# A change to a kernel

A Trainium2 kernel in raw Bass. Each change is traced through the code before it is run; then its result is given, and at the end why.

## The inputs

The reference program's inputs, by name, type and shape:

~~~text
x: float32 [2, 256, 256]
ctx_1024: float32 [2, 4096, 256]
mask_1x1xSxS2_bk1: bool [1, 1, 256, 4096]
L0_xattn_w_q: float32 [256, 256]
L0_xattn_b_q: float32 [256]
L0_xattn_w_k: float32 [256, 256]
L0_xattn_b_k: float32 [256]
L0_xattn_w_v: float32 [256, 256]
L0_xattn_b_v: float32 [256]
L0_xattn_w_o: float32 [256, 256]
L0_xattn_b_o: float32 [256]
L0_attn_Wq: float32 [256, 256]
L0_attn_Wk: float32 [256, 256]
L0_attn_Wv: float32 [512, 256]
L0_attn_Wg: float32 [512, 256]
L0_attn_Wo: float32 [256, 512]
L0_attn_gnorm_w: float32 [128]
L0_ffn_gate_w: float32 [256, 8]
L0_ffn_gate_b: float32 [8]
L0_ffn_expert_w: float32 [8, 256, 256]
L0_ffn_expert_b: float32 [8, 256]
~~~

## The kernel

This version passes the check below. Parts that the changes do not touch are left out, as marked.

~~~python
from contextlib import ExitStack, contextmanager
import numpy as np
import concourse.bass as bass
from concourse import mybir
F32 = mybir.dt.float32
BF16 = mybir.dt.bfloat16
I32 = mybir.dt.int32
U8 = mybir.dt.uint8
U16 = mybir.dt.uint16
ALU = mybir.AluOpType
ACT = mybir.ActivationFunctionType
AXX = mybir.AxisListType.X
AXXY = mybir.AxisListType.XY
P = 128
NB = 2
NQ = 256
D = 256
NKEY = 4096
NBLK = NKEY // P
NH, DK = 16, 16
QT = NQ // P
TT = NB * QT
KIN = D // P
KB = 7
CH = KB * P
HC = CH // 2
G = 4
NG = NH // G
STAGES = NB * NG
E1 = DK + 1
PADV = 32
VROW = NH * E1 + PADV - E1
NCH = 5
W0_OWN = NBLK - KB * (NCH - 1)
FIRST = NBLK - KB
EARLY, LATE = FIRST * P, (KB - 1) * P
K_PART = (0, 1, 2, 0, 1, 0)
Q_PART = (0, 0, 0, 1, 1, 2)
NPROD = len(K_PART)
MROW = NPROD * DK
KROWS = MROW + 3
HF = P // DK
HIDDEN = -1e30
FLOOR_NEG = 1e20
ALL_HIDDEN = QT * (P // 2) * 257
RH, RDK, RDV = 4, 64, 128
# ... lines 47 to 52 stand in the diff
NT = STAGES * TILES
# ... lines 54 to 60 stand in the diff
def tile_steps():
    out = []
    for m in range(NT):
        st, i = divmod(m, TILES)
        if m < FIRST_TILES:
            out.append(-1)
        elif st == 1:
            out.append((m - FIRST_TILES) // 2)
        else:
            out.append(KB * (st - 1) - 4 + KB * i // TILES)
    return out
TILE_STEP = tile_steps()
TILES_AT = {n: [m for m in range(NT) if TILE_STEP[m] == n] for n in range(-1, NU)}
LAST_TILE = [TILE_STEP[st * TILES + TILES - 1] for st in range(STAGES)]
ROWS_AT = {LAST_TILE[st] + 2: st for st in range(1, STAGES)}
# ... lines 76 to 82 left out
A0, QB, S0, OB, XB = 0, 2, 4, 6, 7
XB_USES = [("rows", 0)]
for n_ in range(NU):
    XB_USES += [("out", OUT_AT[n_])] if n_ in OUT_AT else []
    XB_USES += [("rows", ROWS_AT[n_])] if n_ in ROWS_AT else []
# ... lines 88 to 91 left out
PER = {"k_ready": 8, "k_hi": 4, "k_rest": 4, "k_taken": 4, "k_mid": 4, "k_cut": 4, "v_ready": NVP + 2, "v_evac": NVP + 2,
# ... lines 93 to 114 left out
class Chunk:
    def __init__(self, sems, it, loop):
        self.sems, self.it, self.loop = sems, it, loop
# ... lines 118 to 123 left out
    def key(self, name, n):
        if self.loop:
            return self.at(name, n + 1)
        return self.at(name, n) if n else (self.sems["first_" + name], 1)
    def pair(self, kind, n):
        return A0 + 2 * (self.ring_at[kind, n] % 2)
    def key_banks(self, n):
        return S0 if n in (1, 2) and not self.loop else self.pair("k", n)
    def value_bank(self, n):
        return (S0 if self.loop else OB) + n % 2
def build(nc, a):
    with ExitStack() as ctx:
        def sb(name, shape, dt=F32):
            return ctx.enter_context(nc.sbuf_tensor(name, shape, dt))
        def sem(name):
            return ctx.enter_context(nc.semaphore(name))
# ... lines 140 to 146 stand in the diff
        xnT = sb("xnT", [P, KIN, TT * P])
        wq = sb("wq", [P, KIN, D])
        wk = sb("wk", [P, KIN, D])
        wv = sb("wv", [P, KIN, D])
        wo = sb("wo", [P, KIN, D])
        bq = sb("bq", [P, KIN])
        bq4 = sb("bq4", [P, KIN])
        bk = sb("bk", [P, KIN])
        bv = sb("bv", [P, KIN])
        bo_row = sb("bo_row", [P, D])
        w_late = sb("w_late", [P, KIN * (2 * D + 2 * NV) + (NV // P) * D])
        gn = sb("gn", [P, 1])
        rope = sb("rope", [P, 2, QT, RDK // 2])
        decay = sb("decay", [P, RH, 3 * P])
        w_gate = sb("w_gate", [P, KIN, NE])
# ... lines 162 to 181 left out
        mask_all = sb("mask_all", [P, QT, NKEY], U8)
        mask_room = mask_all[:, :, :].rearrange("p t k -> p (t k)").bitcast(F32)
        x1 = mask_room[:, 0:TT * D].rearrange("p (t c) -> p t c", t=TT)
        x2 = mask_room[:, TT * D:2 * TT * D].rearrange("p (t c) -> p t c", t=TT)
        ctxT = sb("ctxT", [P, NB, KIN, CH])
        mask_q0 = sb("mask_q0", [P, QT, P], U8)
        mask_k0 = sb("mask_k0", [P, NQ], U8)
        hide_q0 = sb("hide_q0", [P, QT, P], BF16)
        hide_k0 = sb("hide_k0", [P, NQ], BF16)
        k_full = sb("k_full", [P, 2, CH])
        kpart = sb("kpart", [P, KIN, 3, CH], BF16)
        kstack = sb("kstack", [P, NB, NH, CH], BF16)
        qstack = sb("qstack", [P, NH, NB, NQ], BF16)
        vals = sb("vals", [P, NB, KB, VROW])
# ... lines 196 to 205 left out
        acc = sb("acc", [P, STAGES, TILES, E1])
# ... lines 207 to 221 left out
        q_rest = prob[:, :, :].rearrange("p a b -> p (a b)")[:, 0:KIN * TT * P].rearrange("p (n q) -> p n q", n=NB * KIN)
        w_ret = w_late[:, 0:KIN * (2 * D + 2 * NV)].rearrange("p (c n) -> p c n", c=KIN)
        w_reto = w_late[:, KIN * (2 * D + 2 * NV):].rearrange("p (c n) -> p c n", c=NV // P)
        half = NKEY // 4
# ... lines 226 to 228 left out
        shown_late = w_late[:, 0:LATE].bitcast(BF16).rearrange("p (t k) -> p t k", t=QT)
        hidden_early = w_late[:, LATE:LATE + EARLY // 4].bitcast(BF16)
        unread = w_late[:, LATE + EARLY // 4:LATE + EARLY].bitcast(BF16)
        hide_q = w_late[:, 0:CH].bitcast(BF16).rearrange("p (t k) -> p t k", t=QT)
        hide_k = w_late[:, CH:2 * CH].bitcast(BF16).rearrange("p (t q) -> p t q", t=KB)
        mask_q = w_late[:, 2 * CH:2 * CH + CH // 2].bitcast(U8).rearrange("p (t k) -> p t k", t=QT)
        mask_k = w_late[:, 2 * CH + CH // 2:3 * CH].bitcast(U8).rearrange("p (t q) -> p t q", t=KB)
        ctx_room = ctxT[:, :, :, :].rearrange("p b f k -> p (b f k)")
        w_exp = [ctx_room[:, 0:NE * D].rearrange("p (e n) -> p e n", e=NE),
                 kpart_room[:, 0:2 * NE * D].bitcast(F32).rearrange("p (e n) -> p e n", e=NE)]
        late0 = kstack[:, 0, :, :].rearrange("p h k -> p (h k)").bitcast(F32)
        late1 = kstack[:, 1, :, :].rearrange("p h k -> p (h k)").bitcast(F32)
        late2 = vals[:, :, :, :].rearrange("p b k e -> p (b k e)")
        v_tok = late0[:, 0:TT * NV].rearrange("p (t c) -> p t c", t=TT)
        gated = late0[:, TT * NV:2 * TT * NV].rearrange("p (t c) -> p t c", t=TT)
        tanh_g = late0[:, 4096:5120].rearrange("p (t c) -> p t c", t=2)
        attn = late0[:, 5120:5120 + 2 * 384].rearrange("p (r c) -> p r c", r=2)
        ropes = late0[:, 5888:6912].rearrange("p (t c) -> p t c", t=2)
        qkT = late1[:, 0:4 * TT * P].rearrange("p (f t) -> p f t", f=4)
        yT = late1[:, 2048:4096].rearrange("p (f t) -> p f t", f=4)
        qk_rot = late1[:, 4096:5120].rearrange("p (t c) -> p t c", t=2)
        squares = late1[:, 5120:6144].rearrange("p (t c) -> p t c", t=2)
        at_tok = late2[:, 0:TT * D].rearrange("p (t c) -> p t c", t=TT)
# ... lines 252 to 258 stand in the diff
            proj_ready v_taken tanh_ready rope_read rope_ready gated_ready att_ready att_done ret_ready
            sq_ready y_ready side_ready side_taken neg_max exp_ready w_ready pair_ready pair_read
            dve_post out_written settled windows_added""".split()
        s = {n: sem(n) for n in names}
        q_stacked = [sem(f"q_stacked{n}") for n in range(NB * KIN)]
        mask_loaded = [sem(f"mask_loaded{t}") for t in range(QT)]
        only = Chunk({n: sem(n) for n in [*PER, *("first_k_" + n for n in ("hi", "taken", "mid", "cut"))]}, 0, False)
        loop_sems = {n: sem(f"loop_{n}") for n in PER}
        block = ctx.enter_context(nc.Block())
        def settle(eng):
            eng.sem_inc(s["settled"], 1)
        @contextmanager
        def each_window(eng, count):
            with eng.Fori(0, NCH) as it:
                with eng.If(it < count):
# ... lines 274 to 278 left out
            return eng.value_load(all_fast[0:1, 0:1], min_val=0, max_val=1)
        @block.sync
        def _(sp):
            def load_x(b, loaded):
                tiles = slice(QT * b, QT * b + QT)
                sp.dma_start(x_in[:, tiles, :], a["x"][b * NQ:(b + 1) * NQ, :].rearrange("(t p) c -> p t c", p=P)).then_inc(loaded, 16)
            load_x(0, s["x_loaded"])
            sp.dma_start(wk[:, :, :], a["wk"].rearrange("(c p) n -> p c n", p=P)).then_inc(s["wk_loaded"], 16)
            def load_ctx(b, keys, loaded):
                sp.dma_start(ctxT[:, b, :, keys], a["ctxT"][b, :, FIRST * P + keys.start:FIRST * P + keys.stop].rearrange("(f p) k -> p f k", p=P)
                             ).then_inc(loaded, 16)
            load_ctx(0, slice(0, HC), s["ctx_half"])
            load_ctx(0, slice(HC, CH), only["ctx_loaded0"])
            sp.dma_start(wq[:, :, :], a["wq"].rearrange("(c p) n -> p c n", p=P)).then_inc(s["wq_loaded"], 16)
            load_x(1, s["x_second"])
# ... lines 294 to 302 stand in the diff
                    sp.wait_ge(*c.key(("k_hi", "k_mid", "k_cut")[part], n))
                    for i in range(NPROD):
                        if K_PART[i] == part:
                            sp.dma_start(kstack[i:MROW:NPROD, b, f * HF:(f + 1) * HF, :], kpart[:, f, part, :]).then_inc(c[f"k_stacked{n}"], 16)
            def stack_queries(n, ready):
                b, f = divmod(n, KIN)
                for part, (name, value) in enumerate(ready):
                    if name:
                        sp.wait_ge(s[name], value)
                        for i in range(NPROD):
                            if Q_PART[i] == part:
                                sp.dma_start(qstack[i:MROW:NPROD, f * HF:(f + 1) * HF, b, :], qparts[f][:, part, b * NQ:(b + 1) * NQ]
                                             ).then_inc(q_stacked[n], 16)
            def load_rows(c, st):
                b, g = divmod(st, NG)
                sp.wait_ge(*c.at("mrows_ready", st + 1))
                sp.dma_start(qstack[MROW:KROWS, G * g:G * g + G, b, :], mrows[:, st % 2, :]).then_inc(c[f"mrows_loaded{st % 2}"], 16)
            def late_weights():
                sp.dma_start(w_ret[:, :, :], a["w_ret"].rearrange("(c p) n -> p c n", p=P)).then_inc(s["late_loaded"], 16)
                sp.dma_start(w_reto[:, :, :], a["w_reto"].rearrange("(c p) n -> p c n", p=P)).then_inc(s["late_loaded"], 16)
            def late_constants():
                sp.dma_start(bo_row[:, :], a["bo"].rearrange("(a n) -> a n", a=1).to_broadcast([P, D])).then_inc(s["w_loaded"], 16)
                sp.dma_start(wo[:, :, :], a["wo"].rearrange("(c p) n -> p c n", p=P)).then_inc(s["wo_loaded"], 16)
                sp.dma_start(bv[:, :], a["bv"]).then_inc(s["wo_loaded"], 16)
                sp.dma_start(w_gate[:, :, :], a["w_gate"].rearrange("(c p) n -> p c n", p=P)).then_inc(s["late_loaded"], 16)
                sp.dma_start(b_exp[:, :], a["b_exp"]).then_inc(s["late_loaded"], 16)
                sp.dma_start(rope[:, :, :, :], a["rope"]).then_inc(s["late_loaded"], 16)
                sp.dma_start(decay[:, :, :], a["decay"]).then_inc(s["late_loaded"], 16)
                sp.dma_start(gn[:, :], a["gn"].rearrange("(p a) -> p a", a=1)).then_inc(s["late_loaded"], 16)
                sp.dma_start(gb_row[:, :], a["gb"].rearrange("(a n) -> a n", a=1).to_broadcast([P, NE])).then_inc(s["late_loaded"], 16)
            def late_experts():
                sp.dma_start(w_exp[0], a["w_exp"][:, 0:P, :].rearrange("e p n -> p e n")).then_inc(s["late_loaded"], 16)
                sp.dma_start(w_exp[1], a["w_exp"][:, P:2 * P, :].rearrange("e p n -> p e n")).then_inc(s["late_loaded"], 16)
            def write_out():
                for t in range(TT):
                    sp.wait_ge(s["pair_read"], NE * (t + 1))
                    sp.dma_start(a["out"][t * P:(t + 1) * P, :], x_in[:, t, :]).then_inc(s["out_written"], 16)
                sp.wait_ge(s["out_written"], 16 * TT)
            stack_keys(only, 0)
            stack_queries(0, ((None, 0), ("q0_mid", 1), ("q0_cut", 1)))
# ... lines 343 to 354 stand in the diff
                late_constants()
                load_rows(only, 3)
                load_rows(only, 4)
                sp.wait_ge(*only.key("k_taken", 3))
                sp.wait_ge(*only.at("v_evac", NVP + 2))
                sp.wait_ge(*only.at("k_stacked2", 96))
                sp.wait_ge(*only.at("k_stacked3", 96))
                late_experts()
                for st in range(5, STAGES):
# ... lines 364 to 369 stand in the diff
                with each_window(sp, count) as c:
                    loops_done(sp, c.it)
                    settle(sp)
                    first = sp.value_load(chunk_list[0:1, bass.ds(c.it, 1)], min_val=0, max_val=NBLK - KB)
                    for b in range(NB):
                        sp.dma_start(ctxT[:, b, :, :], a["ctxT"][b, :, bass.ds(first * P, CH)].rearrange("(f p) k -> p f k", p=P)
                                     ).then_inc(c[f"ctx_loaded{b}"], 16)
                    sp.dma_start(mask_q, a["mask"][:, bass.ds(first * P, CH)].rearrange("(t p) k -> p t k", p=P)
                                 ).then_inc(c["masks_loaded"], 16)
                    sp.dma_start(mask_k, a["maskT"][bass.ds(first * P, CH), :].rearrange("(t p) q -> p t q", p=P)
                                 ).then_inc(c["masks_loaded"], 16)
                    for n in range(NB * KIN):
                        stack_keys(c, n)
                    for st in range(STAGES):
                        load_rows(c, st)
                    settle(sp)
                loops_done(sp, count)
                settle(sp)
                late_weights()
                late_constants()
                late_experts()
# ... lines 391 to 407 stand in the diff
                pool.wait_ge(*c.key("k_taken", n))
                if c.loop:
                    settle(pool)
                if n >= 2:
                    pool.wait_ge(*c.at(f"k_stacked{n - 2}", 96))
                    if c.loop:
                        settle(pool)
                pool.tensor_copy(kpart[:, f, 0, :], full).then_inc(c["k_hi"], 1)
                pool.wait_ge(*c.key("k_hi", n))
                if c.loop:
                    settle(pool)
                pool.tensor_tensor(full, full, kpart[:, f, 0, :], ALU.subtract).then_inc(c["k_rest"], 1)
                pool.wait_ge(*c.key("k_rest", n))
                if c.loop:
                    settle(pool)
                pool.tensor_copy(kpart[:, f, 1, :], full).then_inc(c["k_mid"], 1)
                pool.wait_ge(*c.key("k_mid", n))
                if c.loop:
                    settle(pool)
                pool.tensor_tensor(kpart[:, f, 2, :], full, kpart[:, f, 1, :], ALU.subtract).then_inc(c["k_cut"], 1)
            def queries_cut(n):
                b, f = divmod(n, KIN)
                full, part = q_rest[:, n, :], qparts[f][:, :, b * NQ:(b + 1) * NQ]
                pool.wait_ge(s["q_taken"], n)
                pool.tensor_copy(part[:, 0, :], full).then_inc(s["q_hi"], 1)
                pool.wait_ge(s["q_hi"], n)
                pool.tensor_tensor(full, full, part[:, 0, :], ALU.subtract).then_inc(s["q_rested"], 1)
                pool.wait_ge(s["q_rested"], n)
                pool.tensor_copy(part[:, 1, :], full).then_inc(s["q_mid"], 1)
                pool.wait_ge(s["q_mid"], n)
# ... lines 438 to 443 stand in the diff
            def hide_all(c):
                pool.tensor_copy(pad[:, :], pads[:, bass.ds(c.it, 1)]).then_inc(c["pad_taken"], 1)
                pool.wait_ge(*c.at("pad_taken", 1))
                settle(pool)
                pool.wait_ge(*c.at("masks_loaded", 32))
                settle(pool)
                for kt in range(KB):
                    keys = slice(kt * P, (kt + 1) * P)
                    if kt < W0_OWN:
                        pool.tensor_scalar(hide_q[:, :, keys], mask_q[:, :, keys], HIDDEN, None, ALU.mult)
                        ins = pool.tensor_scalar(hide_k[:, kt, :], mask_k[:, kt, :], HIDDEN, None, ALU.mult)
                    else:
                        pool.tensor_scalar(hide_q[:, :, keys], mask_q[:, :, keys], pad[:, 0:1], HIDDEN, ALU.add, ALU.mult)
                        ins = pool.tensor_scalar(hide_k[:, kt, :], mask_k[:, kt, :], pad[:, 0:1], HIDDEN, ALU.add, ALU.mult)
                ins.then_inc(c["hide_ready"], 1)
            def stream_and_bias():
                pool.wait_ge(s["w_loaded"], 16)
                pool.wait_ge(s["x_loaded"], 16)
                pool.wait_ge(s["x_second"], 16)
                pool.wait_ge(q_stacked[0], 96)
                pool.wait_ge(q_stacked[2], 96)
# ... lines 465 to 474 stand in the diff
                with each_window(pool, count) as c:
                    hide_all(c)
                    for n in range(NB * KIN):
                        keys_cut(c, n)
                    for st in range(STAGES):
                        pool.wait_ge(*c.at("alpha_ready", st + 1))
                        settle(pool)
                        pool.tensor_tensor(acc[:, st, :, :], acc[:, st, :, :],
                                           alpha[:, st % 4, :].unsqueeze(2).to_broadcast([P, TILES, E1]), ALU.mult).then_inc(c["scaled"], 1)
                    settle(pool)
                stream_and_bias()
        @block.tensor
        def _(pe):
# ... lines 488 to 494 stand in the diff
                    pe.wait_ge(s["ident_ready"], 16)
                else:
                    pe.wait_ge(*only.key("k_taken", 1))
                for t in range(QT):
                    pe.wait_ge(s["xn_ready"], QT * b + t + 1)
                    for f in range(KIN):
                        mm = pe.transpose(bank[:, S0, f * NQ + t * P:f * NQ + (t + 1) * P], xn[:, QT * b + t, f * P:(f + 1) * P], ident[:, :])
                mm.then_inc(s["xnT_ready"], 1)
            def queries(n):
                b, f = divmod(n, KIN)
                if n == 0:
                    pe.wait_ge(s["wq_loaded"], 16)
                pe.wait_ge(s["xnT_evac"], b + 1)
                out = bank[:, S0 + 1, f * NQ:(f + 1) * NQ] if b else bank[:, QB + f, 0:NQ]
# ... lines 509 to 512 left out
            def release(c, kind, n):
                if kind == "k":
                    return c.key("k_taken", n)
# ... lines 516 to 525 left out
            def keys_half(c, n, h):
                b, f = divmod(n, KIN)
# ... lines 528 to 548 left out
            def values(c, n):
                if n == 0:
                    pe.wait_ge(s["wv_loaded"], 16)
# ... lines 552 to 557 left out
            def max_tile(c, m):
                st, i = divmod(m, TILES)
                b, g = divmod(st, NG)
                qt, j = divmod(i, G)
# ... lines 562 to 566 left out
                if m == 0:
                    pe.wait_ge(s["ident_ready"], 16 + 1)
# ... lines 569 to 572 left out
                    else:
                        pe.wait_ge(s["hide_first"], 2)
                pair = take_pair(c, "m", m)
                h = G * g + j
                for half_ in range(2):
                    out = bank[:, pair + half_, 0:HC]
                    hides = c.loop or half_ == 0
                    mm = pe.matmul(out, qstack[0:MROW, h, b, qt * P:(qt + 1) * P], kstack[0:MROW, b, h, half_ * HC:(half_ + 1) * HC],
# ... lines 581 to 583 left out
                    elif half_ == 0:
                        pe.matmul(out[:, 0:P], identb[:, :], hide_q0[:, qt, :], start=False, stop=True, skip_group_check=True)
                mm.then_inc(c["max_ready"], 1)
            def take_last_bank(c, kind, st):
                n = XB_AT[kind, st]
                if n:
# ... lines 590 to 592 left out
                    pe.wait_ge(*c.at("mrows_ready" if kind == "rows" else "combined", st + 1))
            def turn_rows(c, st):
                pe.wait_ge(*c.at("max_cut", st + 1))
                take_last_bank(c, "rows", st)
# ... lines 597 to 606 left out
            def scores(c, u, jj):
                st, kt = divmod(u, KB)
                b, g = divmod(st, NG)
# ... lines 610 to 616 left out
                else:
                    pe.wait_ge(*c.key("k_taken", 2))
                out = bank[:, S0 + jj, :]
                hides = c.loop or kt == 0
                for hh in range(2):
                    h = G * g + 2 * jj + hh
                    mm = pe.matmul(out[:, hh * NQ:(hh + 1) * NQ], kstack[0:KROWS, b, h, kt * P:(kt + 1) * P], qstack[0:KROWS, h, b, :],
                                   start=(hh == 0 or not hides), stop=not hides, skip_group_check=True)
                if hides:
                    hidden = hide_k[:, kt, :] if c.loop else hide_k0[:, :]
                    mm = pe.matmul(out, identb[:, :], hidden.unsqueeze(1).to_broadcast([P, 2, NQ]),
                                   start=False, stop=True, skip_group_check=True)
                mm.then_inc(c["score_ready"], 1)
            def weighted(c, u):
                st, kt = divmod(u, KB)
                b, g = divmod(st, NG)
                if kt == 0 and st:
                    pe.wait_ge(*c.at("outT_ready", st))
                pe.wait_ge(*c.at("prob_ready", 2 * u + 2))
                for j in range(G):
                    e = (G * g + j) * E1
                    mm = pe.matmul(bank[32 * j:32 * j + PADV, OB, 0:NQ], vals[:, b, kt, e:e + PADV],
                                   prob[:, (2 * u + j // 2) % PROBS, (j % 2) * NQ:(j % 2 + 1) * NQ], start=(kt == 0), stop=(kt == KB - 1),
# ... lines 640 to 650 stand in the diff
                    scores(c, n, 0)
                    if tiles:
                        max_tile(c, tiles.pop(0))
                    scores(c, n, 1)
                    for m in tiles:
                        max_tile(c, m)
                    if n in LATER and not c.loop:
                        kind, i = LATER[n]
                        (keys if kind == "k" else later_values)(c, i)
                    if n:
                        if n == NU // NB + 1:
                            pe.wait_ge(*c.at("v_evac", NVP + 2))
                        weighted(c, n - 1)
                    if n in OUT_AT:
                        turn_outputs(c, OUT_AT[n])
# ... lines 666 to 694 left out
            def attention_out(t):
                pe.wait_ge(s["wo_loaded"], 32)
# ... lines 697 to 706 left out
            def tail_of_all():
# ... lines 708 to 718 left out
                pe.wait_ge(s["late_loaded"], 16 * 10)
# ... lines 720 to 736 left out
                def ret_scores(r):
                    b, h = divmod(r, RH)
# ... lines 739 to 750 left out
                def ret_values(r):
                    b, h = divmod(r, RH)
# ... lines 753 to 809 left out
                for r in range(RH + 2, NB * RH):
                    ret_scores(r)
                    ret_values(r - 1)
                ret_values(NB * RH - 1)
# ... lines 814 to 816 left out
                pe.wait_ge(s["att_done"], NB * RH)
# ... lines 818 to 849 left out
            def odd_late():
                pe.wait_ge(s["odd_ready"], 1)
                shown = shown_late.rearrange("p t k -> p (t k)")
                for i in range(2 * LATE // ODD_LATE):
                    pe.matmul(bank[0:1, OB, 0:ODD_LATE], signs[:, 0:1], shown[:, i * ODD_LATE:(i + 1) * ODD_LATE],
                              start=(i == 0), stop=(i == 2 * LATE // ODD_LATE - 1), skip_group_check=True)
            def odd_early():
                pe.wait_ge(s["odd_ready"], 2)
                for i in range(EARLY // 2 // ODD_EARLY):
                    pe.matmul(bank[0:1, OB, ODD_LATE:ODD_ALL], signs[:, 1:2], hidden_early[:, i * ODD_EARLY:(i + 1) * ODD_EARLY],
                              start=(i == 0), stop=(i == EARLY // 2 // ODD_EARLY - 1), skip_group_check=True)
                pe.wait_ge(s["early_summed"], 2)
                pe.matmul(bank[0:1, OB, ODD_ALL:ODD_ALL + 2], minus[:, :], early_sums[:, :], start=True, stop=True,
                          skip_group_check=True).then_inc(s["odd_summed"], 1)
            pe.wait_ge(s["wk_loaded"], 16)
            keys(only, 0)
            turn_first(0)
            queries(0)
            queries(1)
# ... lines 869 to 874 stand in the diff
            values(only, 3)
            max_tile(only, 2)
            turn_first(1)
            max_tile(only, 3)
            queries(2)
            max_tile(only, 4)
            queries(3)
            max_tile(only, 5)
            pe.wait_ge(*only.at("v_evac", NVP))
            odd_late()
            max_tile(only, 6)
            odd_early()
            max_tile(only, 7)
            keys_half(only, 2, 0)
            turn_rows(only, 0)
# ... lines 890 to 901 left out
            with pe.If(fast < 1):
                pe.wait_ge(s["seen_ready"], 1)
                pe.matmul(bank[0:1, XB, 0:NBLK], ones[:, 0:1], flags[:, :], start=True, stop=True).then_inc(s["seen_summed"], 1)
                pe.wait_ge(s["pad_ready"], 1)
                pe.matmul(bank[:, OB, 0:NCH], ones[0:1, :], pad_row[:, :], start=True, stop=True).then_inc(s["pad_spread"], 1)
# ... lines 907 to 909 left out
                with each_window(pe, count) as c:
                    for n in range(NB * KIN):
# ... lines 912 to 922 left out
                settle(pe)
                turn_at(0)
                turn_at(1)
                attention_out(0)
                attention_out(1)
                tail_of_all()
        @block.scalar
        def _(act):
            act.dma_start(ident[:, :], a["ident"]).then_inc(s["ident_ready"], 16)
            act.dma_start(bk[:, :], a["bk"]).then_inc(s["bias_loaded"], 16)
            act.dma_start(bq[:, :], a["bq"]).then_inc(s["bias_loaded"], 16)
            act.dma_start(mask_q0[:, :, :], a["mask"][:, FIRST * P:(FIRST + 1) * P].rearrange("(t p) k -> p t k", p=P)).then_inc(s["first_masks"], 16)
            act.dma_start(mask_k0[:, :], a["maskT"][FIRST * P:(FIRST + 1) * P, :]).then_inc(s["first_masks"], 16)
            act.wait_ge(s["ident_ready"], 16)
            act.copy(identb[:, :], ident[:, :]).then_inc(s["ident_ready"], 1)
# ... lines 938 to 946 stand in the diff
            def queries_high():
                act.wait_ge(s["q_ready"], 1)
                act.activation(qparts[0][:, 0, 0:NQ], bank[:, QB, 0:NQ], ACT.Identity, bias=bq4[:, 0:1]).then_inc(s["q0_hi"], 1)
                act.wait_ge(s["q0_hi"], 1)
                for i in range(NPROD):
                    if Q_PART[i] == 0:
                        act.dma_start(qstack[i:MROW:NPROD, 0:HF, 0, :], qparts[0][:, 0, 0:NQ]).then_inc(q_stacked[0], 16)
            def queries_out(n):
                b, f = divmod(n, KIN)
                act.wait_ge(s["q_ready"], 4 if b else n + 1)
                src = bank[:, S0 + 1, f * NQ:(f + 1) * NQ] if b else bank[:, QB + f, 0:NQ]
                act.activation(q_rest[:, n, :], src, ACT.Identity, bias=bq4[:, f:f + 1]).then_inc(s["q_taken"], 1)
            def keys_half_out(c, n, h):
                f = n % KIN
                act.wait_ge(*c.at("k_ready", 2 * n + h + 1))
                if c.loop:
                    settle(act)
                if n >= 2 and h == 0:
                    act.wait_ge(*c.key("k_cut", n - 2))
# ... lines 966 to 968 left out
                if h:
                    ins.then_inc(c["k_taken"], 1)
# ... lines 971 to 975 left out
            def values_out(c, n):
# ... lines 977 to 983 left out
                act.copy(vals[:, b, blocks[0]:blocks[0] + nk, 0:NH * E1].rearrange("p k (h e) -> p k h e", e=E1)[:, :, :, 0:DK],
                         src[:, 0:nk * D].rearrange("p (k h d) -> p k h d", k=nk, h=NH)).then_inc(c["v_evac"], 1)
# ... lines 986 to 1005 left out
            def exps(c, n):
                u, jj = divmod(n, 2)
# ... lines 1008 to 1012 left out
                if n == 0:
                    act.wait_ge(s["q0_cut"], 1)
                    act.wait_ge(s["q_cut"], 3)
                act.activation(prob[:, n % PROBS, :], bank[:, S0 + jj, :], ACT.Exp).then_inc(c["prob_ready"], 1)
            def steps(c):
                for n in range(NU):
# ... lines 1019 to 1029 left out
                    if n == AT_TURNED + 1 and not c.loop:
                        act.wait_ge(s["wo_loaded"], 32)
# ... lines 1032 to 1035 left out
            def take_turn(kind, t, out, src, **how):
                assert TURNS[len(takes)] == (kind, t)
                act.wait_ge(s["turned"], len(takes) + 1)
                act.activation(out, src, ACT.Identity if "bias" in how else ACT.Copy, **how).then_inc(s["turn_taken"], 1)
# ... lines 1040 to 1046 left out
            def tail_of_all():
# ... lines 1048 to 1050 left out
                def gate(t):
# ... lines 1052 to 1054 left out
                    act.activation(tanh_g[:, t % 2, :], bank[:, 4, :], ACT.Tanh, scale=0.5).then_inc(s["tanh_ready"], 1)
# ... lines 1056 to 1064 left out
                def take_y(t):
                    take_turn("y", t, yT[:, :, t * P:(t + 1) * P], bank[:, TB, :].rearrange("p (f q) -> p f q", f=4), scale=gn[:, 0:1])
# ... lines 1067 to 1088 left out
                act.wait_ge(s["late_loaded"], 16 * 10)
# ... lines 1090 to 1096 left out
                gate_exp(1)
                take_weights(0)
                take_y(2)
                take_y(3)
                take_weights(1)
                take_xn("n3", 2)
                take_xn("n3", 3)
                gate_exp(2)
                gate_exp(3)
                take_weights(2)
                take_weights(3)
            for h in range(2):
                act.wait_ge(*only.at("k_ready", h + 1))
                act.activation(kpart[:, 0, 0, h * HC:(h + 1) * HC], bank[:, only.key_banks(0) + h, 0:HC], ACT.Identity,
                               bias=bk[:, 0:1]).then_inc(only["first_k_hi"] if h else s["k_half"], 1)
# ... lines 1112 to 1119 stand in the diff
            queries_out(2)
            queries_out(3)
            for t, n in enumerate((EARLY, EARLY // 2)):
                act.wait_ge(mask_loaded[t], 16)
                act.activation(unread[:, t * EARLY:t * EARLY + n], mask_all[:, t, 0:n], ACT.Copy, accum_out=early_sums[:, t:t + 1]).then_inc(s["early_summed"], 1)
            act.wait_ge(s["odd_summed"], 1)
            act.activation(odd_row[:, 0:ODD_ALL + 2], bank[0:1, OB, 0:ODD_ALL + 2], ACT.Copy, accum_out=any_odd[:, :]).then_inc(s["odd_counted"], 1)
            act.wait_ge(s["odd_counted"], 1)
            act.activation(all_fast[:, :], any_odd[:, :], ACT.Relu, scale=-1.0, bias=limit[:, :]).then_inc(s["fast_ready"], 1)
            keys_half_out(only, 2, 0)
            rows_out(only, 0)
            act.wait_ge(*only.at("mrows_ready", 1))
            act.dma_start(qstack[MROW:KROWS, 0:G, 0, :], mrows[:, 0, :]).then_inc(only["mrows_loaded0"], 16)
            keys_half_out(only, 2, 1)
# ... lines 1134 to 1138 left out
            with act.If(fast < 1):
# ... lines 1140 to 1143 left out
                with each_window(act, count) as c:
                    for n in range(NB * KIN):
# ... lines 1146 to 1154 left out
                act.wait_ge(s["wo_loaded"], 32)
# ... lines 1156 to 1159 left out
        def _(dve):
# ... lines 1161 to 1180 left out
            def normalize(which, src, tiles, done, between=(), scale=1.0):
# ... lines 1182 to 1184 left out
                if scale == 1.0:
                    then(which, dve.tensor_scalar(nw[:, 0, 0:m], moments[:, t0:t0 + m, 1], EPS, None, ALU.add))
                else:
                    then(which, dve.tensor_scalar(nw[:, 0, 0:m], moments[:, t0:t0 + m, 1], scale ** -2, EPS * scale ** -2, ALU.mult, ALU.add))
# ... lines 1189 to 1197 left out
            def first_layernorm(b):
                tiles = range(QT * b, QT * b + QT)
                dve.wait_ge(s["x_second" if b else "x_loaded"], 16)
                for t in tiles:
                    pre(dve.bn_stats(stats[:, t, :], x_in[:, t, :]), t == tiles[-1])
                normalize("dve_pre", x_in, tiles, "xn_ready", scale=DK ** -0.5)
# ... lines 1204 to 1206 left out
            for h in range(2):
                part = slice(h * HC, (h + 1) * HC)
                if h:
                    dve.wait_ge(*only.key("k_hi", 0))
# ... lines 1211 to 1214 left out
            dve.wait_ge(*only.key("k_taken", 0))
            dve.tensor_copy(kpart[:, 0, 1, :], rest).then_inc(only["first_k_mid"], 1)
            dve.wait_ge(*only.key("k_mid", 0))
            dve.tensor_tensor(kpart[:, 0, 2, :], rest, kpart[:, 0, 1, :], ALU.subtract).then_inc(only["first_k_cut"], 1)
            part = qparts[0][:, :, 0:NQ]
            dve.wait_ge(s["q0_hi"], 1)
            dve.scalar_tensor_tensor(q_rest[:, 0, :], bank[:, QB, 0:NQ], bq4[:, 0:1], part[:, 0, :], ALU.add, ALU.subtract).then_inc(s["q0_taken"], 1)
            dve.wait_ge(s["q0_taken"], 1)
            dve.tensor_copy(part[:, 1, :], q_rest[:, 0, :]).then_inc(s["q0_mid"], 1)
            dve.wait_ge(s["q0_mid"], 1)
            dve.tensor_tensor(part[:, 2, :], q_rest[:, 0, :], part[:, 1, :], ALU.subtract).then_inc(s["q0_cut"], 1)
            first_layernorm(1)
            def start_again():
                dve.wait_ge(*only.key("k_taken", 2))
                dve.wait_ge(*only.key("k_cut", 1))
                dve.wait_ge(s["q_cut"], 3)
                dve.wait_ge(*only.at("v_evac", NVP))
                dve.wait_ge(*only.at("ctx_loaded1", 16))
                dve.wait_ge(*only.at("mrows_loaded0", 16))
                for n in range(KIN):
# ... lines 1235 to 1241 stand in the diff
                pre(dve.memset(wnd[:, :, :], 1.0))
                dve.sem_inc(s["windows_added"], 1)
            def list_windows():
                pre(dve.tensor_tensor(sums, mask_all[:, 0, :].bitcast(U16), mask_all[:, 1, :].bitcast(U16), ALU.add))
                pairs_ = sums.rearrange("p (c two k) -> p c two k", c=NBLK, two=2)
                pre(dve.tensor_tensor(sums2.rearrange("p (c k) -> p c k", c=NBLK), pairs_[:, :, 0, :], pairs_[:, :, 1, :], ALU.add))
                quads = sums2.rearrange("p (c two k) -> p c two k", c=NBLK, two=2)
                pre(dve.tensor_tensor(sums3.rearrange("p (c k) -> p c k", c=NBLK), quads[:, :, 0, :], quads[:, :, 1, :], ALU.add))
                pre(dve.tensor_reduce(blocks[:, :], sums3.rearrange("p (c k) -> p c k", c=NBLK), AXX, ALU.add))
                dve.tensor_scalar(flags[:, :], blocks[:, :], ALL_HIDDEN - 0.5, None, ALU.is_lt).then_inc(s["seen_ready"], 1)
                dve.wait_ge(s["index_loaded"], 16)
                pre(dve.tensor_scalar(code[:, 0, :], index[:, :], float(KB), float(W0_OWN + 1 - KB), ALU.mult, ALU.add))
                pre(dve.tensor_scalar(code[:, 1, :], code[:, 0, :], 1.0, None, ALU.max))
                starts = code[:, 1, :]
                dve.wait_ge(s["seen_summed"], 1)
# ... lines 1257 to 1264 left out
                dve.scalar_tensor_tensor(pad_row[:, :], index[:, :], wnd[:, 11, 1:2], wnd[:, 7, 0:1].to_broadcast([1, NCH]),
# ... lines 1266 to 1277 left out
            def take_maximum(c, m):
                st, i = divmod(m, TILES)
# ... lines 1280 to 1305 left out
            def combine(c, st):
                src = bank[:, XB, 0:NQ].rearrange("p (i e) -> p i e", e=PADV)[:, :, 0:E1]
# ... lines 1308 to 1332 left out
            def attention_tokens(b):
                groups = slice(b * NG, (b + 1) * NG)
                post(dve.reciprocal(rsum[:, groups, :], acc[:, groups, :, DK]))
                for qt in range(QT):
                    av = acc[:, groups, qt * G:(qt + 1) * G, 0:DK]
                    rv = rsum[:, groups, qt * G:(qt + 1) * G].unsqueeze(3).to_broadcast([P, NG, G, DK])
# ... lines 1339 to 1345 left out
            def tail_of_all():
                attention_tokens(1)
                dve.wait_ge(s["late_loaded"], 16 * 10)
                HP = 2 * RH
                def rope_products(t):
                    dve.wait_ge(s["proj_ready"], 3 * t + 1)
                    qk = bank[:, 2, :].rearrange("p (h e) -> p h e", e=RDK // 2)
                    co, si = (rope[:, i, t % 2, :].unsqueeze(1).to_broadcast([P, 2 * HP, RDK // 2]) for i in (0, 1))
# ... lines 1354 to 1415 left out
                def gate_weights(b):
                    both = slice(QT * b, QT * b + QT)
                    def wide(i):
                        return gw1[:, i, :].unsqueeze(2).to_broadcast([P, QT, NE])
# ... lines 1420 to 1488 left out
def _shape_constants():
# ... lines 1490 to 1498 left out
    decay = np.where(diff >= 0, gamma[None, :, None] ** np.maximum(diff, 0), 0.0) * RDK ** -0.5
    return {"ident": np.eye(P, dtype=np.float32), "index": np.arange(NCH, dtype=np.float32)[None, :],
            "rope": rope, "decay": decay.astype(np.float32)}
def by_head(w):
    return w.reshape(KIN, HF, DK, *w.shape[1:]).swapaxes(1, 2).reshape(w.shape)
def kernel(**inputs):
# ... lines 1505 to 1507 left out
    mask = np.ascontiguousarray(g["mask_1x1xSxS2_bk1"].reshape(NQ, NKEY))
    arrays = {
        "x": g["x"].reshape(NB * NQ, D),
# ... lines 1511 to 1524 left out
    args["kscr"] = nc.dram_tensor("kscr", (NB, KIN, 3, P, CH), BF16, kind="Internal").ap()
    args["qscr"] = nc.dram_tensor("qscr", (KIN, 3, P, TT * P), BF16, kind="Internal").ap()
    args["mscr"] = nc.dram_tensor("mscr", (STAGES, 3 * G, NQ), BF16, kind="Internal").ap()
    args["out"] = nc.dram_tensor("out_x", (NB * NQ, D), F32, kind="ExternalOutput").ap()
    build(nc, args)
    r = run(nc, [{f"in_{k}": v for k, v in arrays.items()}], core_ids=[0])
    return r.results[0]["out_x"].reshape(NB, NQ, D)
~~~

## The check

Each version is built for the chip and then run in the instruction-level simulator with its race detector on. The run must end, and the outputs must be finite and agree with the reference within bounds. A version can fail by a data race, a semaphore race, a deadlock, NaN or inf, wrong values, a read of memory that it has not written, or a refusal by the build. The simulator fills memory that was never written with NaN and refuses most reads of bytes that still belong to an earlier tile.

## Change 1, to the kernel above

~~~diff
--- before.py
+++ after.py
@@ -47,6 +47,7 @@
 NV = RH * RDV
 NE = 8
 EPS = 1e-5
+TWO_ONES = 1.0 + 0x3F80 / 2 ** 23
 RSQRT_MAGIC = float(0x5F3759DF)
 NEWTON = 3
 TILES = QT * G
@@ -54,7 +55,7 @@
 NU = STAGES * KB
 NVP = 4
 PROBS = 6
-WARM_UP = 14
+WARM_UP, KEEP_WARM = 12, 8
 ODD_LATE, ODD_EARLY = 256, 200
 ODD_ALL = ODD_LATE + ODD_EARLY
 FIRST_TILES = 12
@@ -140,7 +141,6 @@
         ident = sb("ident", [P, P])
         identb = sb("identb", [P, P], BF16)
         ones = sb("ones", [P, P])
-        onesb = sb("onesb", [3, 512], BF16)
         x_in = sb("x_in", [P, TT, D])
         xbo = sb("xbo", [P, TT, D])
         xn = sb("xn", [P, TT, D])
@@ -252,7 +252,7 @@
         y_tok = late2[:, 1024:1024 + TT * NV].rearrange("p (t c) -> p t c", t=TT)
         bank = ctx.enter_context(nc.psum_tensor("bank", [P, 8, 512], F32))
         xbank_b = bank[:, XB, :].bitcast(BF16)
-        names = """x_loaded x_second index_loaded wk_loaded wq_loaded wv_loaded w_loaded wo_loaded late_loaded const_ready ident_ready ones_loaded
+        names = """x_loaded x_second index_loaded wk_loaded wq_loaded wv_loaded w_loaded wo_loaded late_loaded const_ready ident_ready ones_ready
             bias_loaded first_masks bias_ready xnT_ready xnT_evac q_ready q0_hi q0_taken q0_mid q0_cut q_taken q_hi q_rested q_mid q_cut dve_pre xn_ready
             ctx_half k_half k2_half hide_first early_summed odd_ready odd_summed odd_counted fast_ready seen_ready seen_summed more_ready pad_ready pad_spread pad_copied
             xbo_ready at_ready at_half o_ready x1_taken n2_ready n3_ready turned turn_taken
@@ -294,9 +294,6 @@
             sp.dma_start(wv[:, :, :], a["wv"].rearrange("(c p) n -> p c n", p=P)).then_inc(s["wv_loaded"], 16)
             for t in range(QT):
                 sp.dma_start(mask_all[:, t, :], a["mask"][t * P:(t + 1) * P, :]).then_inc(mask_loaded[t], 16)
-            sp.wait_ge(s["const_ready"], 1)
-            sp.dma_start(kstack[MROW:KROWS, :, :, :].rearrange("r b h k -> r (b h k)").rearrange("r (n k) -> r n k", k=512),
-                         onesb[:, :].unsqueeze(1).to_broadcast([3, NB * NH * CH // 512, 512])).then_inc(s["ones_loaded"], 16)
             def stack_keys(c, n, parts=(0, 1, 2)):
                 b, f = divmod(n, KIN)
                 for part in parts:
@@ -343,12 +340,14 @@
             load_ctx(1, slice(0, CH), only["ctx_loaded1"])
             stack_queries(1, (("q_hi", 1), ("q_mid", 1), ("q_cut", 1)))
             stack_keys(only, 1)
-            for n in (2, 3):
-                stack_queries(n, (("q_hi", n), ("q_mid", n), ("q_cut", n)))
             fast = is_fast(sp)
+            def stack_second_batch():
+                for n in (2, 3):
+                    stack_queries(n, (("q_hi", n), ("q_mid", n), ("q_cut", n)))
             with sp.If(fast > 0):
                 late_weights()
                 load_rows(only, 1)
+                stack_second_batch()
                 stack_keys(only, 2)
                 load_rows(only, 2)
                 stack_keys(only, 3)
@@ -364,6 +363,7 @@
                     load_rows(only, st)
                 write_out()
             with sp.If(fast < 1):
+                stack_second_batch()
                 sp.dma_start(index[:, :], a["index"]).then_inc(s["index_loaded"], 16)
                 sp.wait_ge(s["more_ready"], 2)
                 count = sp.value_load(n_windows[0:1, 0:1], min_val=1, max_val=NCH)
@@ -391,17 +391,27 @@
                 write_out()
         @block.gpsimd
         def _(pool):
-            for where in (onesb[:, :], ones[:, :], vals[:, :, :, :]):
-                pool.memset(where, 1.0).then_inc(s["const_ready"], 1)
+            pool.memset(ones[:, :], 1.0).then_inc(s["const_ready"], 1)
+            in_heads = vals[:, :, :, 0:NH * E1].rearrange("p b k (h e) -> p (b k) h e", e=E1)
+            pool.memset(in_heads[:, :, :, DK], 1.0)
+            pool.memset(vals[:, :, :, NH * E1:].rearrange("p b k e -> p (b k) e"), 1.0)
             pool.memset(signs[:, 0:1], 1.0)
             pool.memset(signs[:, 1:2], -1.0)
             pool.memset(minus[:, :], -1.0)
             pool.memset(limit[:, :], 1.0 - NQ * EARLY).then_inc(s["const_ready"], 1)
-            pool.wait_ge(s["const_ready"], 4)
-            for t in range(QT):
-                pool.wait_ge(mask_loaded[t], 16)
-            pool.tensor_copy(shown_late[:, :, :], mask_all[:, :, (FIRST + 1) * P:NKEY]).then_inc(s["odd_ready"], 1)
-            pool.tensor_copy(hidden_early[:, :], mask_all[:, 1, EARLY // 2:EARLY]).then_inc(s["odd_ready"], 1)
+            def rows_of_ones(n):
+                b, f = divmod(n, KIN)
+                rows = kstack[MROW:KROWS, b, f * HF:(f + 1) * HF, :].rearrange("r h k -> r (h k)").bitcast(F32)
+                pool.memset(rows, TWO_ONES).then_inc(s["ones_ready"], 1)
+                pool.wait_ge(s["ones_ready"], n + 1)
+            pool.wait_ge(s["const_ready"], 2)
+            rows_of_ones(0)
+            pool.wait_ge(s["xn_ready"], TT)
+            def scan():
+                for t in range(QT):
+                    pool.wait_ge(mask_loaded[t], 16)
+                pool.tensor_copy(shown_late[:, :, :], mask_all[:, :, (FIRST + 1) * P:NKEY]).then_inc(s["odd_ready"], 1)
+                pool.tensor_copy(hidden_early[:, :], mask_all[:, 1, EARLY // 2:EARLY]).then_inc(s["odd_ready"], 1)
             def keys_cut(c, n):
                 f = n % KIN
                 full = k_full[:, n % 2, :]
@@ -438,6 +448,10 @@
                 pool.tensor_tensor(part[:, 2, :], full, part[:, 1, :], ALU.subtract).then_inc(s["q_cut"], 1)
             queries_cut(1)
             keys_cut(only, 1)
+            scan()
+            pool.wait_ge(*only.key("k_cut", 1))
+            pool.wait_ge(s["odd_ready"], 2)
+            rows_of_ones(1)
             queries_cut(2)
             queries_cut(3)
             fast = is_fast(pool)
@@ -465,10 +479,17 @@
                 for t in range(TT):
                     pool.tensor_tensor(xbo[:, t, :], x_in[:, t, :], bo_row[:, :], ALU.add).then_inc(s["xbo_ready"], 1)
             with pool.If(fast > 0):
+                pool.wait_ge(s["q_cut"], 3)
+                rows_of_ones(2)
                 keys_cut(only, 2)
+                pool.wait_ge(*only.key("k_cut", 2))
+                rows_of_ones(3)
                 keys_cut(only, 3)
                 stream_and_bias()
             with pool.If(fast < 1):
+                pool.wait_ge(s["q_cut"], 3)
+                rows_of_ones(2)
+                rows_of_ones(3)
                 pool.wait_ge(s["more_ready"], 2)
                 count = pool.value_load(n_windows[0:1, 0:1], min_val=1, max_val=NCH)
                 pool.wait_ge(s["pad_copied"], 1)
@@ -488,7 +509,7 @@
             def warm_up(count, where):
                 for _ in range(count):
                     pe.matmul(bank[:, where, 0:P], ones[:, :], ones[:, :], start=True, stop=True)
-            pe.wait_ge(s["const_ready"], 2)
+            pe.wait_ge(s["const_ready"], 1)
             warm_up(WARM_UP, S0)
             def turn_first(b):
                 if b == 0:
@@ -640,11 +661,11 @@
                                    tile_position=(0, 32 * j), skip_group_check=True)
                 mm.then_inc(c["prob_used"], 1)
             def steps(c):
-                pe.wait_ge(s["ones_loaded"], 16)
                 for n in range(NU):
                     st, kt = divmod(n, KB)
                     tiles = list(TILES_AT[n])
                     if kt == 0:
+                        pe.wait_ge(s["ones_ready"], st // 2 + 1)
                         pe.wait_ge(*c.at(f"mrows_loaded{st % 2}", 16 * (st // 2 + 1)))
                         if c.loop:
                             settle(pe)
@@ -869,6 +890,8 @@
             keys(only, 1)
             values(only, 0)
             values(only, 1)
+            pe.wait_ge(*only.key("k_taken", 1))
+            warm_up(KEEP_WARM, S0)
             max_tile(only, 0)
             values(only, 2)
             max_tile(only, 1)
@@ -938,9 +961,10 @@
             act.wait_ge(s["bias_loaded"], 32)
             act.mul(bq4[:, :], bq[:, :], DK ** -0.5).then_inc(s["bias_ready"], 1)
             act.wait_ge(s["bias_ready"], 1)
-            act.wait_ge(s["first_masks"], 32)
-            act.activation(hide_q0[:, :, :], mask_q0[:, :, :], ACT.Copy, scale=HIDDEN).then_inc(s["hide_first"], 1)
-            act.activation(hide_k0[:, :], mask_k0[:, :], ACT.Copy, scale=HIDDEN).then_inc(s["hide_first"], 1)
+            def hide_first():
+                act.wait_ge(s["first_masks"], 32)
+                act.activation(hide_q0[:, :, :], mask_q0[:, :, :], ACT.Copy, scale=HIDDEN).then_inc(s["hide_first"], 1)
+                act.activation(hide_k0[:, :], mask_k0[:, :], ACT.Copy, scale=HIDDEN).then_inc(s["hide_first"], 1)
             def turn_out(b):
                 act.wait_ge(s["xnT_ready"], b + 1)
                 act.copy(xnT[:, :, b * NQ:(b + 1) * NQ], bank[:, S0, :].rearrange("p (f q) -> p f q", f=KIN)).then_inc(s["xnT_evac"], 1)
@@ -1112,8 +1136,9 @@
             turn_out(0)
             queries_high()
             queries_out(1)
+            hide_first()
             keys_out(only, 1)
-            act.wait_ge(s["const_ready"], 4)
+            act.wait_ge(s["const_ready"], 2)
             for n in range(NVP):
                 values_out(only, n)
             turn_out(1)
@@ -1235,7 +1260,6 @@
                     dve.wait_ge(*only.at(f"k_stacked{n}", 96))
                 for n in range(NB * KIN):
                     dve.wait_ge(q_stacked[n], 96)
-                dve.wait_ge(s["ones_loaded"], 16)
                 dve.wait_ge(s["odd_ready"], 2)
                 pre(dve.memset(acc[:, :, :, :], 0.0), False)
                 pre(dve.memset(mrun[:, :, :], FLOOR_NEG), False)
~~~

### Trace

1. The diff, hunk by hunk.
- `TWO_ONES` added; `WARM_UP` 14 to 12, `KEEP_WARM` 8.
- `onesb` removed; `ones_loaded` renamed `ones_ready`.
- SP: the DMA of ones into `kstack[MROW:KROWS]` goes, with its wait `const_ready >= 1`.
- SP: `stack_queries(2)`, `(3)` move into both branches as `stack_second_batch`.
- Pool: `vals` is set only at column `DK` of each head and in the tail; `const_ready` totals 2; `rows_of_ones(n)` sets `kstack` rows; the mask copies become `scan()`, after `keys_cut(only, 1)`; new wait `xn_ready >= TT`.
- Pool: `rows_of_ones(1..3)` placed among the cuts.
- PE: `const_ready` 2 to 1; `ones_ready >= st // 2 + 1` per stage; `warm_up(8, S0)` after `values(only, 1)`.
- ACT: the `hide_q0`/`hide_k0` activations move behind `queries_out(1)`; `const_ready` 4 to 2.
- DVE: `start_again` loses the `ones_loaded` wait.

2. The constant and the rows. `1.0 + 0x3F80 / 2 ** 23` has the bits 0x3F800000 + 0x3F80 = 0x3F803F80, two bf16 ones. `MROW` = 6·16 = 96, `KROWS` = 99, so the start partition is 96, a quadrant start. One call covers `HF` = 8 heads × 896 bf16 = 7168 bf16 = 3584 fp32, contiguous, at byte offsets 0, 14336, 28672, 43008. All are multiples of 4 from the tensor's base. GpSimd memset into SBUF is a legal pairing.

3. Coverage for `scores`. Stage st reads heads `G * g + 2 * jj + hh` of batch b = st // 4.
- st 0: b 0, heads 0-3, wait 1, n = 0 sets b 0, heads 0-7.
- st 3: b 0, heads 12-15, wait 2, n = 1 sets heads 8-15.
- st 4: b 1, heads 0-3, wait 3, n = 2.
- st 7: b 1, heads 12-15, wait 4, n = 3.
Can a later increment meet an earlier wait? `pool.wait_ge(s["ones_ready"], n + 1)` follows each memset, so one increment is in flight at a time. `stack_keys` writes `kstack[i:MROW:NPROD]`, last partition 5 + 90 = 95, and `max_tile` reads `0:MROW`: both disjoint from 96-98. The late aliases of `kstack` are used in the tail, behind PE's stage-6 wait for 4.

4. `const_ready`. Pool increments on the `ones` memset and on the `limit` memset. PE waits for 1 before reading `ones`. Could the `limit` increment supply the 1? The Trainium skill, "GPSIMD Engine Reference", states that an instruction completes when all eight cores are done, and that each core takes instructions in turn; the `limit` memset therefore cannot complete ahead of the earlier one. The old code had four increments of this kind unseparated; now two, with `pool.wait_ge(s["const_ready"], 2)` behind. ACT waits for 2, the total, before `values_out`.

5. Are all read bytes of `vals` written? `E1` = 17, `VROW` = 272 + 32 − 17 = 287. `weighted` reads `e:e + PADV`; for head 15 that is 255:287. Columns 0-15 of each head come from `values_out`, column 16 from the first new memset, 272:287 from the second. Head 0 reads 0:32, its own 17 and 15 data columns of head 1, written by the same `act.copy` over all `NH` heads. The pattern `p (b k) h e` merges b (step 7·287) with k (step 287), which is regular; indexing `DK` leaves [128, 14, 16]. The tail is [128, 14, 15]. PE sees these memsets through `ones_ready >= 1`, issued after Pool's wait for 2. For batch 1, `pe.wait_ge(*c.at("v_evac", NVP + 2))` precedes `weighted(c, 28)` at n = 29. The block ranges per `values_out` are left out.

6. The new warm-up into `bank[:, S0, 0:P]`. Who uses bank 4 before it?
- `turn_first(0)` writes it, `turn_out(0)` reads it; `queries(0)` waits `xnT_evac >= 1` on PE.
- `keys(only, 1)` writes banks 4 and 5 (`key_banks` returns `S0` for n = 1). ACT's `keys_out(only, 1)` reads them and raises `k_taken` on the last half. `only.key("k_taken", 1)` is the wait placed right before `warm_up`, the same one `turn_first(1)` uses to reuse this bank.
- `values` uses `OB + n % 2` = 6, 7 outside the loop; `queries(0)`, `(1)` use banks 2, 3.
The next writer is `turn_first(1)` on PE; the Trainium skill, "PSUM — Partial Sum Buffer", states that matmuls start and complete in program order, so its transposes land last. `ones` is covered by `const_ready >= 1`.

7. The moved `hide_first()`. It waits on `first_masks >= 32`, both DMAs, issued by ACT at the start. ACT order: `queries_out(1)`, `hide_first`, `keys_out(only, 1)`. PE's `max_tile` waits on `hide_first` come after PE's wait on `k_taken` 1, so both increments are already issued. No cycle.

8. Pool order and liveness. `xn_ready >= 4` needs `first_layernorm(1)` on DVE, which follows `q0_cut`, needing `q0_hi` from ACT and `x_second`; none depends on Pool. Then `queries_cut(1)` waits `q_taken >= 1` (ACT `queries_out(1)`), `keys_cut(only, 1)` waits `k_taken` 1, `scan()` waits the mask DMAs. `odd_ready` is consumed by PE in `odd_late`, after `queries(3)`. Pool's `queries_cut(2)`, `(3)` need `q_taken` 2, 3 from ACT, which need `q_ready >= 4` from PE `queries(3)`, ahead of `odd_late`. `fast_ready` depends on `odd_summed` and `early_summed`, which need only `scan()`. `max_tile(0..7)` is stage 0: `q_stacked[0]` and `k_stacked0`, both stacked before `is_fast`, by SP and, for part 0 of the queries, by ACT. The chain runs through.

9. `scan()` writes `shown_late` and `hidden_early` in `w_late`; `late_weights` overwrites them after `is_fast(sp)`, which follows `odd_summed`. ACT's `unread` starts at column `LATE + EARLY // 4` = 1568, where `hidden_early` ends. Its later position adds no overlap.

10. SP, fast branch: `load_rows(1)`, second batch, `stack_keys(2)`. Does `mrows_ready >= 2` depend on the second batch? Stage 1 is b 0, heads 4-7, tiles 8-15: `q_stacked[0]` only. Batch 1 queries are first needed at stage 4, tiles 32 onward. `q_cut >= 3` comes from Pool before its branch. What about `q_rest`, an alias of `prob`? Its readers are Pool's cuts and, for query 0, DVE's, and `exps` waits `q0_cut >= 1` and `q_cut >= 3` at n = 0; the moved DMAs read `qparts`. The storage of `qparts` is left out; `stream_and_bias` still waits `q_stacked[2] >= 96` before writing `xbo`. The DMAs write `qstack[..., b = 1]` rows below 96, apart from the `mrows` rows.

11. Fast-branch liveness of `ones_ready`. 2 arrives before Pool's `is_fast`; 3 right after `q_cut >= 3`; 4 after `k_cut` 2, needing `k_taken` 2 from ACT's `keys_half_out(only, 2, 1)`, long before stage 6 (n = 42).

12. Slow branch. SP stacks batch 1 first; `start_again` waits all four `q_stacked` at 96, and `q_cut` 3 exists already. `index` loads afterwards and `more_ready` follows. Pool sets rows 2 and 3 before waiting on `more_ready`. The dropped `ones_loaded` wait in `start_again` guarded no write printed there to `kstack` rows 96-98; PE's per-stage waits order the reads.

13. Weighing. No fault follows from the printed lines. The riskiest new access is `warm_up(KEEP_WARM, S0)` into bank 4 while ACT evacuates keys 1, closed by `pe.wait_ge(*only.key("k_taken", 1))`. Second come the `rows_of_ones` writes, closed by the per-stage `ones_ready` wait. Remaining risk sits in omitted lines: the home of `qparts` and waits inside `max_tile`. The version is expected to pass.

Verdict before the run: it passes the check (chance of passing: 77 in 100).

### Result

The version passed the check.

## Why change 1 passed

A near version failed with a data race:

~~~text
RaceCondition: Serialization hazard (Pool instruction with Q7 core 6 writing SBUF partitions 96-111 then Pool instruction with Q7 core 0 writing SBUF partitions 96-111): the earlier instruction is Pool instruction #10 and engine Pool is only synchronized with Pool instructions through #4 when the current instruction issues; two Q7 cores both reading, or both writing, the same 16 SBUF partitions at the same time can corrupt data and hang the Pool engine (seen on trn2 hardware). Make the Pool engine wait for the earlier instruction's completion before it issues the current one.
Earlier instruction:
[cut]
~~~

From that version to this one:

~~~diff
--- before.py
+++ after.py
@@ -404,4 +404,6 @@
                 rows = kstack[MROW:KROWS, b, f * HF:(f + 1) * HF, :].rearrange("r h k -> r (h k)").bitcast(F32)
                 pool.memset(rows, TWO_ONES).then_inc(s["ones_ready"], 1)
+                pool.wait_ge(s["ones_ready"], n + 1)
+            pool.wait_ge(s["const_ready"], 2)
             rows_of_ones(0)
             pool.wait_ge(s["xn_ready"], TT)
@@ -448,4 +450,6 @@
             keys_cut(only, 1)
             scan()
+            pool.wait_ge(*only.key("k_cut", 1))
+            pool.wait_ge(s["odd_ready"], 2)
             rows_of_ones(1)
             queries_cut(2)
@@ -476,10 +480,13 @@
                     pool.tensor_tensor(xbo[:, t, :], x_in[:, t, :], bo_row[:, :], ALU.add).then_inc(s["xbo_ready"], 1)
             with pool.If(fast > 0):
+                pool.wait_ge(s["q_cut"], 3)
                 rows_of_ones(2)
                 keys_cut(only, 2)
+                pool.wait_ge(*only.key("k_cut", 2))
                 rows_of_ones(3)
                 keys_cut(only, 3)
                 stream_and_bias()
             with pool.If(fast < 1):
+                pool.wait_ge(s["q_cut"], 3)
                 rows_of_ones(2)
                 rows_of_ones(3)
~~~

The weakest place is `pool.memset(rows, TWO_ONES)` into `kstack[MROW:KROWS, ...]`, which starts at partition 96. The deciding rule comes from the message: two Q7 cores writing the same 16 SBUF partitions at once can corrupt data and hang Pool, whatever the bytes. Cores are counted from the operand's start partition, so core 0 runs this memset, while core 6 serves partitions 96-111 in any 128-partition Pool write. The Trainium skill, "GPSIMD Engine Reference", says consecutive Pool instructions are no barrier between cores.

The near version had no wait before `rows_of_ones(0)`, so core 0's write could overlap core 6's share of an earlier full-width instruction. The message cuts the names; the pair is likely one of the opening memsets and `rows_of_ones(0)`.

This version closes that pair with `pool.wait_ge(s["const_ready"], 2)`. The later calls sit behind `k_cut` 1 with `odd_ready >= 2`, `q_cut >= 3` and `k_cut` 2. In the other direction, `pool.wait_ge(s["ones_ready"], n + 1)` holds back the next full-width write. The same rule asks for a wait before each later call (not run singly); the `k_cut` 1 wait may be redundant beside `odd_ready >= 2`, whose copies come later in Pool's order. In the kernel before the change these rows came from an SP DMA, so no Pool core wrote them.

On a chip. No chip run of this version is shown, and a pass in the simulator leaves that open.

The trace in hindsight. The forecast was right. Its reasons were incomplete: no step examined two Q7 cores writing partitions 96-111. Steps 3 and 4 quote `ones_ready >= n + 1` and `const_ready >= 2` only as semaphore counting; the waits on `k_cut`, `odd_ready` and `q_cut` before `rows_of_ones(1..3)` are never explained. Step 2 closes on "a legal pairing"; step 13 ranks the warm-up first and closes the rows by PE's wait alone. No step's numbers are false. Step 8 misstates some dependencies without harm: `q0_hi` does depend on Pool, through PE's wait on `const_ready >= 1`, and `early_summed` comes from ACT after `mask_loaded` and does not need `scan()`. Steps 3, 5, 8, 10 and 12 rested partly on left-out lines; the pass settles, in the simulator, the doubts on `qparts`, the `values_out` ranges and the waits in `max_tile`.

To carry over. When a change adds a Pool write that starts at a partition other than 0 among 128-partition Pool instructions, check for a Pool wait on the completion of the preceding instructions and a wait on its own completion after it, even where the bytes are disjoint.
